# A change to a kernel

A Trainium2 kernel in raw Bass. Each change is traced through the code before it is run; then its result is given, and at the end why.

## The inputs

From the reference program:

~~~python
kernel_name = 'mk_adaln_d1_jaxref_r8_e9f245'
_drawn_inputs = setup_inputs
def setup_inputs(seed: int=0):
    np.random.seed(seed)
    _w = jnp.asarray
    def _L0_attn_setup():
        import jax, jax.numpy as jnp
        import numpy as np
        B, T, D, H = (2, 256, 128, 16)
        DH = D // H
        key = jax.random.key(seed)
        k1, k2, k3 = jax.random.split(key, 3)
        x = jax.random.normal(k1, (B, T, D), dtype=jnp.float32)
        Wqkv = jax.random.normal(k2, (D, 3 * D), dtype=jnp.float32) * (1.0 / np.sqrt(D))
        Wproj = jax.random.normal(k3, (D, D), dtype=jnp.float32) * (1.0 / np.sqrt(D))
        return {'x': x, 'Wqkv': Wqkv, 'Wproj': Wproj}
    _L0_attn_in = _L0_attn_setup()
    def _L0_ffn_setup():
        import jax, jax.numpy as jnp
        import numpy as np
        B, T, D, DFF, E = (4, 256, 128, 512, 8)
        key = jax.random.key(seed)
        ks = jax.random.split(key, 4)
        s_in = 1.0 / np.sqrt(D)
        s_ff = 1.0 / np.sqrt(DFF)
        return {'x': jax.random.normal(ks[0], (B, T, D), dtype=jnp.float32), 'gate_W': jax.random.normal(ks[1], (D, E), dtype=jnp.float32) * s_in, 'gate_b': jnp.zeros((E,), dtype=jnp.float32), 'W1': jax.random.normal(ks[2], (E, D, DFF), dtype=jnp.float32) * s_in, 'b1': jnp.zeros((E, DFF), dtype=jnp.float32), 'W2': jax.random.normal(ks[3], (E, DFF, D), dtype=jnp.float32) * s_ff, 'b2': jnp.zeros((E, D), dtype=jnp.float32)}
    _L0_ffn_in = _L0_ffn_setup()
    _L0_c = _w((lambda *s: np.random.randn(*s).astype(np.float32) * 0.05)(16, 128))
    _L0_wmod = _w((lambda *s: np.random.randn(*s).astype(np.float32) * 0.05)(128, 6 * 128) * 128 ** (-0.5))
    _d = {'L0_attn_x': _L0_attn_in['x'], 'L0_attn_Wqkv': _L0_attn_in['Wqkv'], 'L0_attn_Wproj': _L0_attn_in['Wproj'], 'L0_ffn_gate_W': _L0_ffn_in['gate_W'], 'L0_ffn_gate_b': _L0_ffn_in['gate_b'], 'L0_ffn_W1': _L0_ffn_in['W1'], 'L0_ffn_b1': _L0_ffn_in['b1'], 'L0_ffn_W2': _L0_ffn_in['W2'], 'L0_ffn_b2': _L0_ffn_in['b2'], 'L0_c': _L0_c, 'L0_wmod': _L0_wmod}
    _x0 = _d['L0_attn_x']
    _d['L0_attn_x'] = jax.random.normal(jax.random.fold_in(jax.random.key(seed), 1), (16, 512, 128), dtype=_x0.dtype)
    del _x0
    return _d
def setup_inputs(seed=0):
    import zlib
    import numpy as np
    out = dict(_drawn_inputs(seed))
    spreads = {'L0_ffn_gate_b': (0.0, 0.1), 'L0_ffn_b1': (0.0, 0.483), 'L0_ffn_b2': (0.0, 0.333)}
    factors = {}
    for name, (base, spread) in spreads.items():
        noise = np.random.default_rng([zlib.crc32(name.encode()), seed]).standard_normal(out[name].shape)
        drawn = base * np.exp(spread * noise) if base else spread * noise
        out[name] = jnp.asarray(drawn.astype(out[name].dtype))
    for name, factor in factors.items():
        out[name] = (out[name] * factor).astype(out[name].dtype)
    return out
~~~

## The kernel

This version passes the check below. Parts that the changes do not touch are left out, as marked.

~~~python
from contextlib import ExitStack
import concourse.bass as bass
from concourse import mybir
ALU = mybir.AluOpType
ACT = mybir.ActivationFunctionType
F32 = mybir.dt.float32
BF16 = mybir.dt.bfloat16
I32 = mybir.dt.int32
U32 = mybir.dt.uint32
AX_X = mybir.AxisListType.X
P = 128
PARTS = 3
NEG = -1e30
BANK = 512
EPS = 1e-5
SLOTS = 40
GROUP_SLOTS = 10
PE_XT, PE_Q, PE_K, PE_V = 8, 11, 16, 17
PE_AT, PE_PROJ, PE_H2T, PE_LOGIT, PE_LOGIT_T, PE_RANK = 14, 19, 31, 33, 35, 38
PE_MAX_T = (29, 6)
PV_SLOTS = (4, 6, 8, 9)
def block_kernel(nc, x, Wqkv, Wproj, gate_W, gate_b, W1, b1, W2, b2, c, wmod, out):
    NB, T, D = x.shape
    E = gate_W.shape[1]
    DFF = W1.shape[2]
    H = 16
    DH = D // H
    NT = T // P
    NG = H // 4
    N = NB * T
    SCALE = float(DH) ** -0.5
    ROWS = PARTS * PARTS * DH
    ROWS_MAX = ROWS + PARTS
    CAP = N + P
    SPARE = E * CAP
    RW = 388
    IDX = 3 * D
    TILES = N // P + E
    FC = DFF // P
    RING = 8
    NO_TOKEN = float(2 * N)
    assert T == BANK and D == P and NT == 4 and NG == 4 and NB % 2 == 0 and NB >= 8 and TILES % RING == 0
    parts_d = nc.dram_tensor("parts_d", [2, PARTS, DH, H, T], BF16).ap()
    mod_d = nc.dram_tensor("mod_d", [NB, 4, D], F32).ap()
    rows_d = nc.dram_tensor("rows_d", [E * CAP + P, RW], F32).ap()
    b1_d = nc.dram_tensor("b1_d", [PARTS, E * DFF], BF16).ap()
    b2_d = nc.dram_tensor("b2_d", [PARTS, E * D], BF16).ap()
    ctx = ExitStack()
    with ctx:
        def sb(name, shape, dt=F32):
            return ctx.enter_context(nc.sbuf_tensor(name, shape, dt))
        def psum(name, shape, dt=F32):
            return ctx.enter_context(nc.psum_tensor(name, shape, dt))
        def sem(name):
            return ctx.enter_context(nc.semaphore(name))
# ... lines 56 to 63 left out
        before = sb("before", [P, P], BF16)
# ... lines 65 to 73 left out
        half = sb("half", [P, NT])
# ... lines 75 to 84 left out
        NBIAS = (E * DFF + E * D) // P
# ... lines 86 to 103 left out
        HH = H // 2
# ... lines 105 to 168 left out
        names = """passed const_done ident_done gate_w_zero w_loaded c_loaded c_exp_done silu_done cT_ready cT_done
            modps_ready modn_done modT_ready modT_done modout_done mod_stored bias_loaded bias_step
            bias_stored bias_rows_loaded stacks_ones vaug_ones pv_zero setup_dve
            pad_done wffn_loaded""".split()
        names += """x_loaded ln1_stat ln1_mv rstd1_add rstd1_done xhat_done xT_ready hT_done qk_ready qk_copied
            r1_done qm_done ql_done v_ready v_copied""".split()
        names += """sn_ready sn_read rmax_done neg_hi neg_rest neg_mid neg_done maxT_ready neg_copied
            """.split()
        names += """st_ready exp_done masked pv_ready pv_copied pvT_ready rsum_done pvn_done""".split()
        names += """res_loaded wpg_done aT_ready aT_copied proj_ready x1_done ln2_stat ln2_mv rstd2_add rstd2_done
            xhat2_done h2m_done h2_done h2T_ready h2T_copied lgT_ready lgT_copied lg_ready lg_read lmax_done
            first_done fmax_done onehot_done rank_ready posm_done posm_sel pos_done base_done pos_u_done idx_moved
# ... lines 181 to 183 left out
        S = {n: sem(n) for n in names}
# ... lines 185 to 190 left out
        def after(eng, name, per, b, k):
            s = S[name] if isinstance(name, str) else name
            v = per * b + k
            if isinstance(v, int) and v <= 0:
                return
            eng.wait_ge(s, v)
        def stand(eng):
            eng.sem_inc(S["passed"], 1)
        def after_scatter(eng, b, par):
            after(eng, scattered[par], 32, b - par, 64)
        STACK_DMAS = 4
        block = ctx.enter_context(nc.Block())
        def steps(eng, step):
            for s in range(6):
                step(s, s % 2, s < NB, 1 <= s <= NB, s >= 2, s >= 3)
            with eng.Fori(3, NB // 2) as i:
                step(2 * i, 0, True, True, True, True)
                step(2 * i + 1, 1, True, True, True, True)
            for s in range(NB, NB + 3):
                step(s, s % 2, False, s <= NB, s <= NB + 1, True)
        @block.sync
        def _(sp):
# ... lines 213 to 235 left out
            sp.wait_ge(S["mod_stored"], 16)
            def step(s, p, qkv, mx, soft, close):
                b = s
                if not isinstance(s, int) or s + 1 < NB:
# ... lines 240 to 243 left out
                if soft:
                    load_max(s - 2, p, 1)
                if qkv:
                    for i in range(2):
                        for g in range(NG):
                            after(sp, stack_loaded[g], 16 * STACK_DMAS, b - 1, 16 * STACK_DMAS) if i == 0 else None
                        after(sp, "ql_done", 2, b, i + 1)
                        for j in range(PARTS):
# ... lines 252 to 255 left out
                for g in range(NG):
                    if g == NG - 1 and mx:
                            load_max(s - 1, 1 - p, 0)
                    if qkv:
                        after(sp, "st_ready", SLOTS, b - 2, GROUP_SLOTS * (g + 1))
                        q_d = parts_d[0].rearrange("i d h n -> (i d) (h n)")[:, 4 * g * T:4 * (g + 1) * T]
# ... lines 262 to 283 left out
            def load_max(b, par, half):
                after(sp, "neg_copied", 2, b, half + 1)
                sp.dma_start(qst[par][ROWS:ROWS_MAX, HH * half:HH * (half + 1), :], neg_T[:, :])\
                    .then_inc(max_loaded[half], 16)
            def xt_d(b):
                return x[b].rearrange("(t p) d -> p t d", p=P)
            def mod_row(b):
                return mod_d[b]
            sp.dma_start(w1[:, :].rearrange("p (e f) -> p e f", e=E), W1.rearrange("e p f -> p e f"))\
                .then_inc(S["wffn_loaded"], 16)
# ... lines 294 to 311 left out
            def load(k, r):
                if not isinstance(k, int):
                    after(sp, "y_done", 1, k, 1 - RING)
                    after(sp, "idx_done", 1, k, 1 - RING)
                row = sp.value_load(t_row_i[0:1, bass.ds(k, 1)], min_val=0, max_val=SPARE)
                sp.dma_start(rows[r], rows_d[bass.ds(row, P), :]).then_inc(row_loaded[r], 16)
# ... lines 318 to 323 left out
        def _(pool):
# ... lines 325 to 367 left out
            def rstd(mv, var, r, add, done, b):
                g.tensor_tensor(var[:, :], mv[:, :, 1], eps[:, :], op=ALU.add).then_inc(S[add], 1)
                after(pool, add, 1, b, 1)
                g.tensor_tensor(r[:, :], var[:, :], half[:, :], op=ALU.pow).then_inc(S[done], 1)
            def split(b, i):
                after(pool, "qk_copied", 4, b, 2 * i + 2)
                g.tensor_tensor(qk_r[:, i, :], qk_f[:, i, :], qk_parts[:, i, 0, :], op=ALU.subtract)\
                    .then_inc(S["r1_done"], 1)
            def split_last(b, i):
                after(pool, "qm_done", 2, b, i + 1)
                g.tensor_tensor(qk_parts[:, i, 2, :], qk_r[:, i, :], qk_parts[:, i, 1, :], op=ALU.subtract)\
                    .then_inc(S["ql_done"], 1)
            def mask(b, pair):
                after(pool, "exp_done", SLOTS, b, 5 * (pair + 1))
                stand(pool)
                v = probs[pair // 2 % 2][:, 5 * (pair % 2):5 * (pair % 2) + 5, :]
                for blocks, n in ((v[:, 0:4:2, 0:P], (2, 1)),
                                  (v[:, 1:5:2, 0:2 * P].rearrange("p a (b n) -> p a b n", b=2), (2, 2)),
                                  (v[:, 4, :].rearrange("p (a n) -> p a n", a=2)[:, :, 0:P], (2, 1))):
                    pat = [[0, n[0]], [0, n[1]], [1, P]] if n[1] > 1 else [[0, n[0]], [1, P]]
                    last = g.affine_select(out=blocks, in_=blocks, compare_op=ALU.is_ge, fill=0.0, base=0,
                                           pattern=pat, channel_multiplier=-1)
                last.then_inc(S["masked"], 1)
            def step(s, p, qkv, mx, soft, close):
                for q in range(SLOTS):
                    if soft and q % 5 == 1 and q > 1:
                        mask(s - 2, q // 5 - 1)
                    if qkv and q == 2:
                        after(pool, "ln1_mv", NT, s, NT)
                        after(pool, "xhat_done", NT, s - 1, NT)
                        rstd(mv1, var1, rstd1, "rstd1_add", "rstd1_done", s)
                    if close and q == 3:
                        b = s - 3
                        after(pool, "res_loaded", 48, b, 48)
                        after(pool, "proj_ready", 1, b - 1, 1)
                        g.tensor_tensor(wpg[:, :], wproj[:, :], modb[:, 1 - p, 0, :], op=ALU.mult)\
                            .then_inc(S["wpg_done"], 1)
                        after_scatter(pool, b - 2, 1 - p)
                        stand(pool)
                        col = pack[1 - p][:, :, IDX:IDX + 1]
                        g.tensor_scalar(col, col, float(2 * T), None, op0=ALU.add).then_inc(S["idx_moved"], 1)
                    if qkv and q == PE_Q + 3:
                        split(s, 0)
                    if qkv and q == PE_Q + 5:
                        split_last(s, 0)
                    if qkv and q == PE_K + 3:
                        split(s, 1)
                    if qkv and q == PE_K + 5:
                        split_last(s, 1)
                    if close and q == PE_PROJ + 5:
                        after(pool, "ln2_mv", NT, s - 3, NT)
                        after(pool, "xhat2_done", NT, s - 4, NT)
                        rstd(mv2, var2, rstd2, "rstd2_add", "rstd2_done", s - 3)
                    if close and q == PE_PROJ + 8:
                        b = s - 3
                        mb = modb[:, 1 - p, :, :]
                        after(pool, "xhat2_done", NT, b, NT)
                        g.tensor_tensor(h2m[:, :, :], xhat2[:, :, :],
                                        mb[:, 1, :].unsqueeze(1).to_broadcast([P, NT, D]), op=ALU.mult)\
                            .then_inc(S["h2m_done"], 1)
                        after(pool, "h2m_done", 1, b, 1)
                        g.tensor_tensor(pack[1 - p][:, :, 0:D], h2m[:, :, :],
                                        mb[:, 2, :].unsqueeze(1).to_broadcast([P, NT, D]), op=ALU.add)\
                            .then_inc(S["h2_done"], 1)
                if soft:
                    mask(s - 2, 7)
                if close:
                    b = s - 3
                    after(pool, "pos_u_done", 1, b, 1)
# ... lines 437 to 440 left out
                    for t in range(NT):
                        g.indirect_dma_start(
                            out=rows_d, out_offset=bass.IndirectOffsetOnAxis(ap=pos_u[:, 1 - p, t:t + 1], axis=0),
                            in_=pack[1 - p][:, t, :], in_offset=None, bounds_check=E * CAP - 1, oob_is_err=False)\
                            .then_inc(scattered[1 - p], 16)
            steps(pool, step)
            def store(k, r, n):
                after(pool, row_loaded[r], 16, n, 16)
                after(pool, out_stored[r], 16, n - 1, 16)
                stand(pool)
                g.tensor_copy(idx_u[:, r:r + 1], rows[r][:, IDX:IDX + 1]).then_inc(S["idx_done"], 1)
                pool.wait_ge(S["idx_done"], k + 1)
                pool.wait_ge(S["y_done"], k + 1)
                stand(pool)
                g.indirect_dma_start(
                    out=out.rearrange("b t d -> (b t) d"),
                    out_offset=bass.IndirectOffsetOnAxis(ap=idx_u[:, r:r + 1], axis=0),
                    in_=y_b[r], in_offset=None, bounds_check=N - 1, oob_is_err=False).then_inc(out_stored[r], 16)
            for r in range(RING):
                store(r, r, 0)
# ... lines 461 to 466 left out
        def _(act):
# ... lines 468 to 471 left out
            def copy_out(dst, src, name):
                a.activation(dst, src, ACT.Copy).then_inc(S[name], 1)
            def exp(b, q):
                gr = q // GROUP_SLOTS
                if q % GROUP_SLOTS == 0:
                    after(act, "pv_ready", NG, b, gr - 1)
                after(act, "st_ready", SLOTS, b, q + 1)
                a.activation(probs[gr % 2][:, q % GROUP_SLOTS, :], st_ps[:, q % 2, :], ACT.Exp, scale=SCALE)\
                    .then_inc(S["exp_done"], 1)
            def pv_copy(b, gr):
                after(act, "pv_ready", NG, b, gr + 1)
                after(act, "pvT_ready", NG, b, gr - 1)
                copy_out(pvs[:, gr % 2, :], pv_ps[:, :], "pv_copied")
            def step(s, p, qkv, mx, soft, close):
                for q in range(SLOTS):
                    if close and q == 0:
                        pv_copy(s - 3, 2)
                    if close and q == 10:
                        pv_copy(s - 3, 3)
                    if soft and q == 20:
                        pv_copy(s - 2, 0)
                    if soft and q == 30:
                        pv_copy(s - 2, 1)
                    if qkv and q == PE_XT + 1:
                        after(act, "xT_ready", 1, s, 1)
                        after(act, "v_ready", 1, s - 2, 1)
                        a.activation(hT[:, p, :], m0_ps[:, :], ACT.Identity, bias=modT[:, 0, bass.ds(s, 1)],
                                     scale=modT[:, 1, bass.ds(s, 1)]).then_inc(S["hT_done"], 1)
                    for i, at in ((0, PE_Q + 1), (1, PE_K + 1)):
                        if qkv and q == at:
                            after(act, "qk_ready", 2, s, i + 1)
                            copy_out(qk_f[:, i, :], m0_ps[:, :], "qk_copied")
                        if qkv and q == at + 1:
                            after(act, parts_stored[i], 16 * PARTS, s - 1, 16 * PARTS)
                            copy_out(qk_parts[:, i, 0, :], m0_ps[:, :], "qk_copied")
                    if mx and q == PE_V + 2:
                        b = s - 1
                        after(act, "v_ready", 1, b, 1)
                        after(act, "pv_ready", NG, b - 2, NG)
                        a.activation(vaug[1 - p][:, :, :, 0:DH],
                                     m1_ps[:, :].rearrange("p (t h d) -> p t h d", t=NT, h=H), ACT.Copy)\
                            .then_inc(S["v_copied"], 1)
                    for half, there, b in ((0, mx, s - 1), (1, soft, s - 2)):
                        if there and q == PE_MAX_T[half] + 1 + (half == 0):
                            after(act, "maxT_ready", 2, b, half + 1)
                            after(act, max_loaded[1 - half], 16, b - (1 - half), 16)
                            copy_out(neg_T[:, :], m1_ps[0:PARTS * HH, :].bitcast(BF16)[:, 0:T], "neg_copied")
                    if close and q == PE_AT + 1:
                        after(act, "aT_ready", 1, s - 3, 1)
                        after(act, "proj_ready", 1, s - 4, 1)
                        copy_out(attnT[:, :], m0_ps[:, :], "aT_copied")
                    if close and q == PE_H2T + 1:
                        after(act, "h2T_ready", 1, s - 3, 1)
                        after(act, "lgT_ready", 1, s - 4, 1)
                        copy_out(h2T[:, :], m0_ps[:, :], "h2T_copied")
                    if close and q == PE_LOGIT + 1:
                        after(act, "lgT_ready", 1, s - 3, 1)
                        after(act, "lg_ready", 1, s - 4, 1)
                        copy_out(logitT[:, :], m0_ps[:, 0:P], "lgT_copied")
                    if soft:
                        exp(s - 2, q)
            steps(act, step)
            def gelu(k, r):
                act.wait_ge(S["hB_ready"], k + 1)
                if not (isinstance(k, int) and k < 2):
                    after(act, "gT_ready", 1, k, -1)
                a.activation(hg[r], h_ps[:, r, :], ACT.Gelu).then_inc(S["gelu_done"], 1)
# ... lines 539 to 544 left out
        def _(pe):
            t_ = nc.tensor
            def mm(o, l, r, start=True, stop=True):
                return t_.matmul(o, l, r, start=start, stop=stop, skip_group_check=True)
            pe.wait_ge(S["const_done"], 16)
            pe.wait_ge(S["silu_done"], 1)
# ... lines 551 to 563 left out
            def sn_unit(b, par, u):
# ... lines 565 to 568 left out
                o = sn_ps[:, u % 3, :]
                parts = {0: [(0, 3, 0)], 1: [(0, 0, 0), (0, 2, P)], 2: [(1, 3, 0)], 3: [(1, 0, 0), (1, 2, P)],
                         4: [(0, 1, 0), (1, 1, 2 * P)]}[k]
                for hd, t, col in parts:
                    h = 2 * pair + hd
                    mm(o[:, col:col + (t + 1) * P], qst[par][0:ROWS, h, t * P:(t + 1) * P],
# ... lines 575 to 577 left out
            def st_unit(b, par, u):
# ... lines 579 to 582 left out
                o = st_ps[:, u % 2, :]
                parts = {0: [(0, 0, 0)], 1: [(0, 3, 0), (0, 1, P)], 2: [(1, 0, 0)], 3: [(1, 3, 0), (1, 1, P)],
                         4: [(0, 2, 0), (1, 2, 2 * P)]}[k]
                for hd, t, col in parts:
                    h = 2 * pair + hd
                    last = mm(o[:, col:col + T - t * P], kst[par][0:ROWS_MAX, h, t * P:(t + 1) * P],
                              qst[par][0:ROWS_MAX, h, t * P:T])
                last.then_inc(S["st_ready"], 1)
            def pv(b, par, gr, j):
                if j == 0:
                    after(pe, "masked", H // 2, b, 2 * gr + 2)
                    after(pe, "pv_copied", NG, b, gr)
                    after(pe, "v_copied", 1, b, 1)
                for hd in range(4):
                    base_u, X = 5 * (hd // 2), hd % 2
                    u, col = {0: (2 * X, 0), 1: (2 * X + 1, P), 2: (4, 2 * P * X), 3: (2 * X + 1, 0)}[j]
                    last = mm(pv_ps[32 * hd:32 * hd + DH + 1, j * P:T], vaug[par][:, j, 4 * gr + hd, :],
                              probs[gr % 2][:, base_u + u, col:col + T - j * P], start=j == 0, stop=j == NT - 1)
                if j == NT - 1:
                    last.then_inc(S["pv_ready"], 1)
            def pv_transpose(b, gr):
                after(pe, "pv_copied", NG, b, gr + 1)
                for t in range(NT):
                    last = t_.transpose(m1_ps[:, t * P:(t + 1) * P], pvs[:, gr % 2, t * P:(t + 1) * P], ident[:, :])
                last.then_inc(S["pvT_ready"], 1)
            def four_transposes(ps, src, name):
                for t in range(NT):
                    last = t_.transpose(ps[:, t * P:(t + 1) * P], src[:, t, :], ident[:, :])
                last.then_inc(S[name], 1)
            def step(s, p, qkv, mx, soft, close):
                for q in range(SLOTS):
                    later = not isinstance(s, int)
                    if close and q == 2:
                        after(pe, "pvn_done", NG, s - 3, 2)
                        pv_transpose(s - 3, 2)
                    if close and q == 12:
                        if later or s - 2 < NB:
                            after(pe, "neg_copied", 2, s - 2, 2)
                        after(pe, "pvn_done", NG, s - 3, 3)
                        pv_transpose(s - 3, 3)
                    if soft and q == 22:
                        if later or s - 1 < NB:
                            after(pe, "v_copied", 1, s - 1, 1)
                        after(pe, "neg_copied", 2, s - 2, 2)
                        after(pe, "pvn_done", NG, s - 3, NG)
                        pv_transpose(s - 2, 0)
                    if soft and q == 32:
                        if later or s - 1 < NB:
                            after(pe, "neg_copied", 2, s - 1, 1)
                        after(pe, "pvn_done", NG, s - 2, 1)
                        pv_transpose(s - 2, 1)
                    if qkv and q == PE_XT:
                        after(pe, "xhat_done", NT, s, NT)
                        after(pe, "qk_copied", 4, s - 1, 4)
                        after(pe, "base_done", 1, s - 4, 1)
                        four_transposes(m0_ps, xhat, "xT_ready")
                    for i, at in ((0, PE_Q), (1, PE_K)):
                        if qkv and q == at:
                            after(pe, "hT_done", 1, s, 1)
                            after(pe, "qk_copied", 4, s, 2 * i)
                            if i == 1:
                                after(pe, "aT_copied", 1, s - 3, 1)
                            mm(m0_ps[:, :], wqkv[:, i * D:(i + 1) * D], hT[:, p, :]).then_inc(S["qk_ready"], 1)
                    if mx and q == PE_V:
                        after(pe, "hT_done", 1, s - 1, 1)
                        after(pe, "neg_copied", 2, s - 2, 2)
                        after(pe, "pvn_done", NG, s - 3, NG)
                        for t in range(NT):
                            last = mm(m1_ps[:, t * P:(t + 1) * P], hT[:, 1 - p, t * P:(t + 1) * P],
                                      wqkv[:, 2 * D:3 * D])
                        last.then_inc(S["v_ready"], 1)
                    for half, there, b in ((0, mx, s - 1), (1, soft, s - 2)):
                        if there and q == PE_MAX_T[half]:
                            if half == 0:
                                after(pe, "v_copied", 1, b, 1)
                                after(pe, "pvn_done", NG, b - 1, 1)
                            else:
                                after(pe, "neg_copied", 2, b, 1)
                                after(pe, "pvn_done", NG, b - 1, 3)
                            after(pe, "neg_done", 2, b, half + 1)
                            for t in range(NT):
                                last = t_.transpose(
                                    m1_ps[0:PARTS * HH, :].bitcast(BF16)[:, t * P:(t + 1) * P],
                                    neg_parts[:, half, t, :, :].rearrange("p i h -> p (i h)"), ident_b[:, :])
                            last.then_inc(S["maxT_ready"], 1)
                    if close:
                        b = s - 3
                        if q == PE_AT:
                            after(pe, "pvn_done", NG, b, NG)
                            if qkv:
                                after(pe, "qk_copied", 4, s, 2)
                            else:
                                after(pe, "base_done", 1, b - 1, 1)
                            four_transposes(m0_ps, attn[:, :, :, :].rearrange("p t h d -> p t (h d)"), "aT_ready")
                        if q == PE_PROJ:
                            after(pe, "aT_copied", 1, b, 1)
                            after(pe, "wpg_done", 1, b, 1)
                            if qkv:
                                after(pe, "qk_copied", 4, s, 4)
                            for t in range(NT):
                                last = mm(m0_ps[:, t * P:(t + 1) * P], attnT[:, t * P:(t + 1) * P], wpg[:, :])
                            last.then_inc(S["proj_ready"], 1)
                        if q == PE_H2T:
                            after(pe, "x1_done", 1, b, 1)
                            after(pe, "h2_done", 1, b, 1)
                            four_transposes(m0_ps, pack[1 - p][:, :, 0:D], "h2T_ready")
                        if q == PE_LOGIT:
                            after(pe, "h2T_copied", 1, b, 1)
                            for t in range(NT):
                                last = mm(m0_ps[32 * t:32 * t + 32, 0:P], gate_w[:, :], h2T[:, t * P:(t + 1) * P])
                            last.then_inc(S["lgT_ready"], 1)
                        if q == PE_LOGIT_T:
                            after(pe, "lgT_copied", 1, b, 1)
                            t_.transpose(m0_ps[:, 0:P], logitT[:, :], ident[:, :]).then_inc(S["lg_ready"], 1)
                        if q == PE_RANK:
                            after(pe, "onehot_done", 1, b, 1)
                            after(pe, "lg_read", 1, b, 1)
                            for t in range(NT + 1):
                                o = m0_ps[:, t * E:(t + 1) * E]
                                for u in range(min(t, NT)):
# ... lines 703 to 705 left out
                            last.then_inc(S["rank_ready"], 1)
                    if mx:
                        sn_unit(s - 1, 1 - p, q)
                    if soft:
                        st_unit(s - 2, p, q)
                    if q % GROUP_SLOTS in PV_SLOTS:
                        j = PV_SLOTS.index(q % GROUP_SLOTS)
                        gr = q // GROUP_SLOTS - 1
                        if gr < 0 and close:
                            pv(s - 3, 1 - p, 3, j)
                        if gr >= 0 and soft:
# ... lines 717 to 721 left out
            def load_expert(k):
                return pe.value_load(t_e_i[0:1, bass.ds(k, 1)], min_val=0, max_val=E - 1)
            def turn(k, rb, n):
                r = rb % 2
                after(pe, row_loaded[rb], 16, n, 16)
                if not (isinstance(k, int) and k < 2):
                    after(pe, "tB_copied", 1, k, -1)
                t_.transpose(hT_ps[r][:, 0:P], rows[rb][:, 0:D], ident[:, :]).then_inc(S["tB_ready"], 1)
            def up(k, r):
                e = load_expert(k)
                if not (isinstance(k, int) and k < 2):
                    after(pe, "gelu_done", 1, k, -1)
                mm(h_ps[:, r, :], ones3[:, :], b1p[:, bass.ds(e * DFF, DFF)], stop=False)
                after(pe, "tB_copied", 1, k, 1)
                mm(h_ps[:, r, :], h2T_b[r], w1[:, bass.ds(e * DFF, DFF)], start=False).then_inc(S["hB_ready"], 1)
            def turn_hidden(k, r):
                after(pe, "gelu_done", 1, k, 1)
                if not (isinstance(k, int) and k < 2):
                    after(pe, "gT_copied", 1, k, -1)
                for f in range(FC):
                    last = t_.transpose(gT_ps[:, r, f * P:(f + 1) * P], hg[r][:, f * P:(f + 1) * P], ident[:, :])
                last.then_inc(S["gT_ready"], 1)
            def down(k, r):
                e = load_expert(k)
                if not (isinstance(k, int) and k < 2):
                    after(pe, "ygb_done", 1, k, -1)
                mm(y_ps[r][:, 0:D], ones3[:, :], b2p[:, bass.ds(e * D, D)], stop=False)
                after(pe, "gT_copied", 1, k, 1)
                for f in range(FC):
                    last = mm(y_ps[r][:, 0:D], hgT[r][:, f * P:(f + 1) * P],
                              w2[:, bass.ds(e * (FC * D) + f * D, D)], start=False, stop=f == FC - 1)
                last.then_inc(S["yB_ready"], 1)
# ... lines 754 to 774 left out
        def _(dve):
            v = nc.vector
            dve.wait_ge(S["c_exp_done"], 1)
            dve.wait_ge(S["c_loaded"], 32)
            v.tensor_scalar(c_exp[:, :], c_exp[:, :], 1.0, None, op0=ALU.add).then_inc(S["setup_dve"], 1)
            dve.wait_ge(S["setup_dve"], 1)
            v.reciprocal(c_exp[:, :], c_exp[:, :]).then_inc(S["setup_dve"], 1)
            dve.wait_ge(S["setup_dve"], 2)
            v.tensor_tensor(c_silu[:, :], c_in[:, :], c_exp[:, :], op=ALU.mult).then_inc(S["silu_done"], 1)
            dve.wait_ge(S["cT_ready"], 1)
            v.tensor_copy(c_T[:, :], m0_ps[:, 0:NB]).then_inc(S["cT_done"], 1)
# ... lines 786 to 792 left out
            dve.wait_ge(S["modT_done"], 1)
            v.tensor_scalar(modT[:, 1, :], modT[:, 1, :], 1.0, None, op0=ALU.add).then_inc(S["modT_done"], 1)
            v.memset(pv_ps[:, :], 0.0).then_inc(S["pv_zero"], 1)
            dve.wait_ge(S["modn_done"], 2)
            n0 = 2
            for src, dst in ((2, 0), (5, 3)):
                v.tensor_scalar(mod_t0[:, :], mod_n[:, src, :], 0.0, 2.0, op0=ALU.is_ge, op1=ALU.mult)\
                    .then_inc(S["setup_dve"], 1)
                v.scalar_tensor_tensor(out=mod_t1[:, :], in0=mod_n[:, src, :], scalar=-1.0, in1=mod_n[:, src, :],
                                       op0=ALU.mult, op1=ALU.max).then_inc(S["setup_dve"], 1)
                n0 += 2
                dve.wait_ge(S["setup_dve"], n0)
                v.tensor_scalar(mod_t1[:, :], mod_t1[:, :], 0.25, None, op0=ALU.max).then_inc(S["setup_dve"], 1)
                n0 += 1
                dve.wait_ge(S["setup_dve"], n0)
                v.scalar_tensor_tensor(out=mod_out[:, dst, :], in0=mod_t0[:, :], scalar=-1.0, in1=mod_t1[:, :],
                                       op0=ALU.add, op1=ALU.mult).then_inc(S["setup_dve"], 1)
                n0 += 1
                dve.wait_ge(S["setup_dve"], n0)
            v.tensor_scalar(mod_out[:, 1, :], mod_n[:, 4, :], 1.0, None, op0=ALU.add).then_inc(S["setup_dve"], 1)
            v.tensor_copy(mod_out[:, 2, :], mod_n[:, 3, :]).then_inc(S["setup_dve"], 1)
            dve.wait_ge(S["setup_dve"], n0 + 2)
# ... lines 815 to 817 left out
            dve.wait_ge(S["bias_step"], 1)
            v.tensor_tensor(bias_r[:, :], bias_in[:, :], bias_parts[:, 0, :], op=ALU.subtract)\
                .then_inc(S["bias_step"], 1)
            dve.wait_ge(S["bias_step"], 2)
            v.tensor_copy(bias_parts[:, 1, :], bias_r[:, :]).then_inc(S["bias_step"], 1)
            dve.wait_ge(S["bias_step"], 3)
            v.tensor_tensor(bias_parts[:, 2, :], bias_r[:, :], bias_parts[:, 1, :], op=ALU.subtract)\
                .then_inc(S["bias_step"], 2)
            dve.wait_ge(S["const_done"], 16)
            dve.wait_ge(S["w_loaded"], 64)
            def layer_stats(src, tiles, stats, stat):
                for t in tiles:
                    v.bn_stats(stats[:, t, :], src(t)).then_inc(S[stat], 1)
            def layer_mv(stats, mv, stat, mvd, b):
                after(dve, stat, NT, b, NT)
                stand(dve)
                for t in range(NT):
                    v.bn_aggr(mv[:, t, :], stats[:, t, :]).then_inc(S[mvd], 1)
            def normalise(dst, src, tiles, mv, r, name):
                for t in tiles:
                    v.tensor_scalar(dst[:, t, :], src(t), mv[:, t, 0:1], r[:, t:t + 1],
                                    op0=ALU.subtract, op1=ALU.mult).then_inc(S[name], 1)
            def divide(b, gr):
                after(dve, "pvT_ready", NG, b, gr + 1)
                m = m1_ps[:, :].rearrange("p (t h d) -> p t h d", t=NT, h=4)
                v.reciprocal(rsum[:, :, :], m[:, :, :, DH]).then_inc(S["rsum_done"], 1)
                after(dve, "rsum_done", NG, b, gr + 1)
                if gr == 0:
                    after(dve, "aT_ready", 1, b - 1, 1)
                v.tensor_tensor(attn[:, :, 4 * gr:4 * gr + 4, :], m[:, :, :, 0:DH],
                                rsum[:, :, :].unsqueeze(3).to_broadcast([P, NT, 4, DH]), op=ALU.mult)\
                    .then_inc(S["pvn_done"], 1)
            def row_maxima(b, half):
                after(dve, "sn_read", 2 * SLOTS, b, SLOTS * (half + 1))
                by_head = rmax[:, :, HH * half:HH * (half + 1)].rearrange("p t (a x) -> p t a x", x=2)
                bm = bmax[:, 4 * half:4 * half + 4, :, :]
                v.tensor_reduce(by_head[:, 3, :, :], bm[:, :, 0:4:2, :], axis=AX_X, op=ALU.max)\
                    .then_inc(S["rmax_done"], 1)
                v.tensor_reduce(by_head[:, 2, :, :], bm[:, :, 1:5:2, 1:4], axis=AX_X, op=ALU.max)\
                    .then_inc(S["rmax_done"], 1)
                v.tensor_reduce(by_head[:, 1, :, :], bm[:, :, 4, :].rearrange("p a (x k) -> p a x k", x=2),
                                axis=AX_X, op=ALU.max).then_inc(S["rmax_done"], 1)
                v.tensor_copy(by_head[:, 0, :, :], bm[:, :, 1:5:2, 0]).then_inc(S["rmax_done"], 1)
            def negate(b, half):
                m, r, parts = rmax[:, :, HH * half:HH * (half + 1)], neg_r[:, half, :, :], neg_parts[:, half, :, :, :]
                after(dve, "rmax_done", 8, b, 4 * half + 4)
                after(dve, "maxT_ready", 2, b - 1, half + 1)
                v.tensor_scalar(parts[:, :, 0, :], m, -1.0, None, op0=ALU.mult).then_inc(S["neg_hi"], 1)
                after(dve, "neg_hi", 2, b, half + 1)
                v.scalar_tensor_tensor(out=r, in0=m, scalar=-1.0, in1=parts[:, :, 0, :],
                                       op0=ALU.mult, op1=ALU.subtract).then_inc(S["neg_rest"], 1)
                after(dve, "neg_rest", 2, b, half + 1)
                v.tensor_copy(parts[:, :, 1, :], r).then_inc(S["neg_mid"], 1)
                after(dve, "neg_mid", 2, b, half + 1)
                v.tensor_tensor(parts[:, :, 2, :], r, parts[:, :, 1, :], op=ALU.subtract)\
                    .then_inc(S["neg_done"], 1)
            def choose(b):
                after(dve, "lg_ready", 1, b, 1)
                m = m0_ps[:, 0:P].rearrange("p (t e) -> p t e", t=NT)[:, :, 0:E]
                v.tensor_tensor(logit[:, :, :], m, gate_bias[:, :].unsqueeze(1).to_broadcast([P, NT, E]), op=ALU.add)\
                    .then_inc(S["lg_read"], 1)
                after(dve, "lg_read", 1, b, 1)
                v.tensor_reduce(lmax[:, :], logit[:, :, :], axis=AX_X, op=ALU.max).then_inc(S["lmax_done"], 1)
                after(dve, "lmax_done", 1, b, 1)
                v.tensor_tensor(first[:, :, :], logit[:, :, :], lmax[:, :].unsqueeze(2).to_broadcast([P, NT, E]),
                                op=ALU.is_ge).then_inc(S["first_done"], 1)
                after(dve, "first_done", 2, b, 1)
                v.tensor_tensor(first[:, :, :], first[:, :, :], rank_of_e[:, :].unsqueeze(1).to_broadcast([P, NT, E]),
                                op=ALU.mult).then_inc(S["first_done"], 1)
                after(dve, "first_done", 2, b, 2)
                v.tensor_reduce(fmax[:, :], first[:, :, :], axis=AX_X, op=ALU.max).then_inc(S["fmax_done"], 1)
                after(dve, "fmax_done", 1, b, 1)
                after(dve, "rank_ready", 1, b - 1, 1)
                v.tensor_tensor(onehot[:, :, :], rank_of_e[:, :].unsqueeze(1).to_broadcast([P, NT, E]),
                                fmax[:, :].unsqueeze(2).to_broadcast([P, NT, E]), op=ALU.is_equal)\
                    .then_inc(S["onehot_done"], 1)
            def place(b, par):
                after(dve, "rank_ready", 1, b, 1)
                m = m0_ps[:, 0:(NT + 1) * E].rearrange("p (t e) -> p t e", t=NT + 1)
                after(dve, "base_done", 1, b - 1, 1)
                v.tensor_tensor(posm[:, :, :], m[:, 0:NT, :], base[:, :].unsqueeze(1).to_broadcast([P, NT, E]),
                                op=ALU.add).then_inc(S["posm_done"], 1)
                after(dve, "posm_done", 1, b, 1)
                v.tensor_tensor(base[:, :], m[:, NT, :], base[:, :], op=ALU.add).then_inc(S["base_done"], 1)
                v.tensor_tensor(posm[:, :, :], posm[:, :, :], onehot[:, :, :], op=ALU.mult).then_inc(S["posm_sel"], 1)
                after(dve, "posm_sel", 1, b, 1)
                v.tensor_reduce(pos[:, :], posm[:, :, :], axis=AX_X, op=ALU.add).then_inc(S["pos_done"], 1)
                after(dve, "pos_done", 1, b, 1)
                after_scatter(dve, b - 2, par)
                v.tensor_copy(pos_u[:, par, :], pos[:, :]).then_inc(S["pos_u_done"], 1)
            def step(s, p, qkv, mx, soft, close):
# ... lines 909 to 911 left out
                for q in range(SLOTS):
                    if qkv and q == 0:
                        after(dve, "x_loaded", 16, s, 16)
                        after(dve, "rstd1_add", 1, s - 1, 1)
                    if qkv and q < 2:
                        layer_stats(xs, (2 * q, 2 * q + 1), stats1, "ln1_stat")
                    if qkv and q == 2:
                        layer_mv(stats1, mv1, "ln1_stat", "ln1_mv", s)
                    if qkv and q == 5:
                        after(dve, "rstd1_done", 1, s, 1)
                        after(dve, "xT_ready", 1, s - 1, 1)
                    if qkv and q in (5, 6):
                        normalise(xhat, xs, (2 * q - 10, 2 * q - 9), mv1, rstd1, "xhat_done")
                    for i, at in ((0, PE_Q + 4), (1, PE_K + 4)):
                        if qkv and q == at:
                            after(dve, "r1_done", 2, s, i + 1)
                            v.tensor_copy(qk_parts[:, i, 1, :], qk_r[:, i, :]).then_inc(S["qm_done"], 1)
                    if q % GROUP_SLOTS == 3:
                        gr = (q // GROUP_SLOTS - 2) % NG
                        if gr >= 2 and close:
                            divide(b, gr)
                        if gr < 2 and soft:
                            divide(s - 2, gr)
                    if close and q == PE_PROJ + 1:
                        after(dve, "proj_ready", 1, b, 1)
                        after(dve, "res_loaded", 48, b, 48)
                        after_scatter(dve, b - 2, 1 - p)
                        v.tensor_tensor(pack[1 - p][:, :, D:2 * D], m0_ps[:, :].rearrange("p (t d) -> p t d", t=NT),
                                        xres[:, 1 - p, :, :], op=ALU.add).then_inc(S["x1_done"], 1)
                    if close and q == PE_PROJ + 2:
                        after(dve, "x1_done", 1, b, 1)
                        after(dve, "rstd2_add", 1, b - 1, 1)
                    if close and q in (PE_PROJ + 2, PE_PROJ + 3):
                        t = 2 * (q - PE_PROJ - 2)
                        layer_stats(x1s, (t, t + 1), stats2, "ln2_stat")
                    if close and q == PE_PROJ + 4:
                        layer_mv(stats2, mv2, "ln2_stat", "ln2_mv", b)
                    if close and q == PE_PROJ + 6:
                        after(dve, "rstd2_done", 1, b, 1)
                        after(dve, "h2m_done", 1, b - 1, 1)
                    if close and q in (PE_PROJ + 6, PE_PROJ + 7):
                        t = 2 * (q - PE_PROJ - 6)
                        normalise(xhat2, x1s, (t, t + 1), mv2, rstd2, "xhat2_done")
                    if mx:
                        after(dve, "sn_ready", SLOTS, s - 1, q + 1)
                        v.tensor_reduce(bmax[:, q // 5, q % 5, :],
                                        sn_ps[:, q % 3, :].rearrange("p (k n) -> p k n", k=4),
                                        axis=AX_X, op=ALU.max).then_inc(S["sn_read"], 2)
                    for half, there, mb in ((0, mx, s - 1), (1, soft, s - 2)):
                        if there and q == PE_MAX_T[half] - 5:
                            row_maxima(mb, half)
                        if there and q == PE_MAX_T[half] - 2:
                            negate(mb, half)
                    if close and q == PE_LOGIT_T + 1:
                        choose(b)
                    if close and q == PE_RANK + 1:
                        place(b, 1 - p)
            steps(dve, step)
            dve.wait_ge(S["base_done"], NB)
            dve.wait_ge(S["const_done"], 16)
            n = [0]
            def link(ins):
                n[0] += 1
                ins.then_inc(S["tab_step"], 1)
                dve.wait_ge(S["tab_step"], n[0])
            v.tensor_copy(base_i[:, :], base[0:1, :]).then_inc(S["base_i_done"], 1)
            link(v.tensor_tensor(cnt[:, :], base[0:1, :], e_cap[:, :], op=ALU.subtract))
            link(v.tensor_tensor(nt_cmp[:, :, :], cnt[:, :].unsqueeze(2).to_broadcast([1, E, N // P]),
                                 m_128[:, :].unsqueeze(1).to_broadcast([1, E, N // P]), op=ALU.is_gt))
            link(v.tensor_reduce(nt_e[:, :], nt_cmp[:, :, :], axis=AX_X, op=ALU.add))
            link(v.tensor_tensor(nt_m[:, :, :], low_e[:, :, :], nt_e[:, :].unsqueeze(1).to_broadcast([1, E, E]),
                                 op=ALU.mult))
            link(v.tensor_reduce(nt_end[:, :], nt_m[:, :, :], axis=AX_X, op=ALU.add))
            link(v.tensor_tensor(t_ge[:, :, :], t_iota[:, :].unsqueeze(2).to_broadcast([1, TILES, E]),
                                 nt_end[:, :].unsqueeze(1).to_broadcast([1, TILES, E]), op=ALU.is_ge))
            link(v.tensor_tensor(t_gn[:, :, :], t_ge[:, :, :], nt_e[:, :].unsqueeze(1).to_broadcast([1, TILES, E]),
                                 op=ALU.mult))
            link(v.tensor_reduce(t_e[:, :], t_ge[:, :, :], axis=AX_X, op=ALU.add))
            link(v.tensor_reduce(t_b[:, :], t_gn[:, :, :], axis=AX_X, op=ALU.add))
            link(v.tensor_tensor(t_row[:, :], t_iota[:, :], t_b[:, :], op=ALU.subtract))
            link(v.tensor_scalar(t_row[:, :], t_row[:, :], float(P), None, op0=ALU.mult))
            link(v.scalar_tensor_tensor(out=t_row1[:, :], in0=t_e[:, :], scalar=float(CAP), in1=t_row[:, :],
                                        op0=ALU.mult, op1=ALU.add))
            link(v.tensor_scalar(t_row_i[:, :], t_row1[:, :], float(SPARE), None, op0=ALU.min))
            link(v.tensor_scalar(t_e_i[:, :], t_e[:, :], float(E - 1), None, op0=ALU.min))
            v.tensor_copy(t_b[:, :], t_e[:, :]).then_inc(S["tab_done"], 1)
            def tile_in(k, r):
                dve.wait_ge(S["tB_ready"], k + 1)
                if not (isinstance(k, int) and k < 2):
                    after(dve, "hB_ready", 1, k, -1)
                v.tensor_copy(h2T_b[r], hT_ps[r][:, 0:P]).then_inc(S["tB_copied"], 1)
            def tile_hidden(k, r):
                dve.wait_ge(S["gT_ready"], k + 1)
                if not (isinstance(k, int) and k < 2):
                    after(dve, "yB_ready", 1, k, -1)
                v.tensor_copy(hgT[r], gT_ps[:, r, :]).then_inc(S["gT_copied"], 1)
            def tile_close(k, rb, n):
                r = rb % 2
                dve.wait_ge(S["yB_ready"], k + 1)
                after(dve, row_loaded[rb], 16, n, 16)
                v.tensor_tensor(ygb[r], y_ps[r][:, 0:D], rows[rb][:, 2 * D:3 * D], op=ALU.mult)\
                    .then_inc(S["ygb_done"], 1)
                dve.wait_ge(S["ygb_done"], k + 1)
                if not (isinstance(n, int) and n == 0):
                    after(dve, out_stored[rb], 16, n - 1, 16)
                v.tensor_tensor(y_b[rb], ygb[r], rows[rb][:, D:2 * D], op=ALU.add).then_inc(S["y_done"], 1)
# ... lines 1018 to 1032 left out
_INS = ["L0_attn_x", "L0_attn_Wqkv", "L0_attn_Wproj", "L0_ffn_gate_W", "L0_ffn_gate_b", "L0_ffn_W1", "L0_ffn_b1",
        "L0_ffn_W2", "L0_ffn_b2", "L0_c", "L0_wmod"]
def kernel(**inputs):
# ... lines 1036 to 1041 left out
    for name in _INS:
        a = _np.ascontiguousarray(inputs[name])
        arrays[f"in_{name}_dram"] = a
        args.append(nc.dram_tensor(f"in_{name}_dram", a.shape, _mybir.dt.from_np(a.dtype), kind="ExternalInput").ap())
    shape = inputs["L0_attn_x"].shape
    args.append(nc.dram_tensor("out_0_dram", shape, F32, kind="ExternalOutput").ap())
    block_kernel(nc, *args)
    r = _run(nc, [arrays], core_ids=[0])
    return r.results[0]["out_0_dram"]
~~~

## The check

Each version is built for the chip and then run in the instruction-level simulator with its race detector on. The run must end, and the outputs must be finite and agree with the reference within bounds. A version can fail by a data race, a semaphore race, a deadlock, NaN or inf, wrong values, a read of memory that it has not written, or a refusal by the build. The simulator fills memory that was never written with NaN and refuses most reads of bytes that still belong to an earlier tile. The race detector takes semaphore waits and drains, with what follows from them, as order. Queue order serves between TensorE's matmuls and transposes, except in the row-tile case below; on another engine it does not order a compute instruction's write after an earlier compute instruction's read, whatever the distance. It also counts as data races, when nothing orders them, two engines on one PSUM bank and 32-partition quadrant, reads included; two matmuls from different row tiles of one tiling mode into one bank and quadrant; and two Pool instructions in which different Q7 cores both read or both write the same 16 partitions, the cores being counted from each operand's start partition. A wait on an engine's compute instruction covers its earlier compute instructions. Most reads of SBUF or PSUM bytes last written under another tensor's name are refused, padding included.

## Change 1, to the kernel above

~~~diff
--- before.py
+++ after.py
@@ -15,9 +15,9 @@
 EPS = 1e-5
 SLOTS = 40
 GROUP_SLOTS = 10
-PE_XT, PE_Q, PE_K, PE_V = 8, 11, 16, 17
-PE_AT, PE_PROJ, PE_H2T, PE_LOGIT, PE_LOGIT_T, PE_RANK = 14, 19, 31, 33, 35, 38
-PE_MAX_T = (29, 6)
+PE_XT, PE_Q, PE_K, PE_V = 8, 10, 13, 18
+PE_AT, PE_PROJ, PE_H2T, PE_LOGIT, PE_LOGIT_T, PE_RANK = 16, 19, 31, 33, 35, 39
+PE_MAX_T = (28, 7)
 PV_SLOTS = (4, 6, 8, 9)
 def block_kernel(nc, x, Wqkv, Wproj, gate_W, gate_b, W1, b1, W2, b2, c, wmod, out):
     NB, T, D = x.shape
@@ -504,7 +504,7 @@
                         if qkv and q == at + 1:
                             after(act, parts_stored[i], 16 * PARTS, s - 1, 16 * PARTS)
                             copy_out(qk_parts[:, i, 0, :], m0_ps[:, :], "qk_copied")
-                    if mx and q == PE_V + 2:
+                    if mx and q == PE_V + 1:
                         b = s - 1
                         after(act, "v_ready", 1, b, 1)
                         after(act, "pv_ready", NG, b - 2, NG)
@@ -512,7 +512,7 @@
                                      m1_ps[:, :].rearrange("p (t h d) -> p t h d", t=NT, h=H), ACT.Copy)\
                             .then_inc(S["v_copied"], 1)
                     for half, there, b in ((0, mx, s - 1), (1, soft, s - 2)):
-                        if there and q == PE_MAX_T[half] + 1 + (half == 0):
+                        if there and q == PE_MAX_T[half] + 1:
                             after(act, "maxT_ready", 2, b, half + 1)
                             after(act, max_loaded[1 - half], 16, b - (1 - half), 16)
                             copy_out(neg_T[:, :], m1_ps[0:PARTS * HH, :].bitcast(BF16)[:, 0:T], "neg_copied")
@@ -640,8 +640,6 @@
                         if qkv and q == at:
                             after(pe, "hT_done", 1, s, 1)
                             after(pe, "qk_copied", 4, s, 2 * i)
-                            if i == 1:
-                                after(pe, "aT_copied", 1, s - 3, 1)
                             mm(m0_ps[:, :], wqkv[:, i * D:(i + 1) * D], hT[:, p, :]).then_inc(S["qk_ready"], 1)
                     if mx and q == PE_V:
                         after(pe, "hT_done", 1, s - 1, 1)
@@ -670,15 +668,13 @@
                         if q == PE_AT:
                             after(pe, "pvn_done", NG, b, NG)
                             if qkv:
-                                after(pe, "qk_copied", 4, s, 2)
+                                after(pe, "qk_copied", 4, s, 4)
                             else:
                                 after(pe, "base_done", 1, b - 1, 1)
                             four_transposes(m0_ps, attn[:, :, :, :].rearrange("p t h d -> p t (h d)"), "aT_ready")
                         if q == PE_PROJ:
                             after(pe, "aT_copied", 1, b, 1)
                             after(pe, "wpg_done", 1, b, 1)
-                            if qkv:
-                                after(pe, "qk_copied", 4, s, 4)
                             for t in range(NT):
                                 last = mm(m0_ps[:, t * P:(t + 1) * P], attnT[:, t * P:(t + 1) * P], wpg[:, :])
                             last.then_inc(S["proj_ready"], 1)
@@ -858,14 +854,16 @@
                 v.tensor_reduce(by_head[:, 1, :, :], bm[:, :, 4, :].rearrange("p a (x k) -> p a x k", x=2),
                                 axis=AX_X, op=ALU.max).then_inc(S["rmax_done"], 1)
                 v.tensor_copy(by_head[:, 0, :, :], bm[:, :, 1:5:2, 0]).then_inc(S["rmax_done"], 1)
-            def negate(b, half):
+            def negate(b, half, first_two):
                 m, r, parts = rmax[:, :, HH * half:HH * (half + 1)], neg_r[:, half, :, :], neg_parts[:, half, :, :, :]
-                after(dve, "rmax_done", 8, b, 4 * half + 4)
-                after(dve, "maxT_ready", 2, b - 1, half + 1)
-                v.tensor_scalar(parts[:, :, 0, :], m, -1.0, None, op0=ALU.mult).then_inc(S["neg_hi"], 1)
-                after(dve, "neg_hi", 2, b, half + 1)
-                v.scalar_tensor_tensor(out=r, in0=m, scalar=-1.0, in1=parts[:, :, 0, :],
-                                       op0=ALU.mult, op1=ALU.subtract).then_inc(S["neg_rest"], 1)
+                if first_two:
+                    after(dve, "rmax_done", 8, b, 4 * half + 4)
+                    after(dve, "maxT_ready", 2, b - 1, half + 1)
+                    v.tensor_scalar(parts[:, :, 0, :], m, -1.0, None, op0=ALU.mult).then_inc(S["neg_hi"], 1)
+                    after(dve, "neg_hi", 2, b, half + 1)
+                    v.scalar_tensor_tensor(out=r, in0=m, scalar=-1.0, in1=parts[:, :, 0, :],
+                                           op0=ALU.mult, op1=ALU.subtract).then_inc(S["neg_rest"], 1)
+                    return
                 after(dve, "neg_rest", 2, b, half + 1)
                 v.tensor_copy(parts[:, :, 1, :], r).then_inc(S["neg_mid"], 1)
                 after(dve, "neg_mid", 2, b, half + 1)
@@ -958,10 +956,10 @@
                                         sn_ps[:, q % 3, :].rearrange("p (k n) -> p k n", k=4),
                                         axis=AX_X, op=ALU.max).then_inc(S["sn_read"], 2)
                     for half, there, mb in ((0, mx, s - 1), (1, soft, s - 2)):
-                        if there and q == PE_MAX_T[half] - 5:
+                        if there and q == PE_MAX_T[half] - 6:
                             row_maxima(mb, half)
-                        if there and q == PE_MAX_T[half] - 2:
-                            negate(mb, half)
+                        if there and q in (PE_MAX_T[half] - 4, PE_MAX_T[half] - 3):
+                            negate(mb, half, q == PE_MAX_T[half] - 4)
                     if close and q == PE_LOGIT_T + 1:
                         choose(b)
                     if close and q == PE_RANK + 1:
~~~

### Trace

1. The hunks in order.
 - Constants: Q moves 11 to 10, K 16 to 13, V 17 to 18, AT 14 to 16, RANK 38 to 39, and MAX_T (29, 6) to (28, 7). They place PE work on `m0_ps` and `m1_ps` and the dependent work of ACT, DVE and Pool.
 - ACT's `v_copied` copy goes from `PE_V + 2` to `PE_V + 1`, both 19.
 - ACT's `neg_copied` copy uses `+ 1` for both halves: slots 29 and 8.
 - K loses its wait on `aT_copied`.
 - AT waits for `qk_copied` 4 instead of 2, and PROJ loses its `qk_copied` wait.
 - `negate` is split into two calls: `neg_hi` and `neg_rest`, then `neg_mid` and `neg_done`.
 - `row_maxima` is called at MAX_T - 6, and `negate` at MAX_T - 4 and MAX_T - 3.

2. `m0_ps` on PE in a middle step s=6 now runs XT 8, Q 10, K 13, AT 16, PROJ 19, H2T 31, LOGIT 33, LOGIT_T 35, RANK 39. Can Q overwrite the transposes before ACT reads them? Q waits `after(pe, "hT_done", 1, s, 1)`, value 7, incremented by the activation that reads `m0_ps`. K waits `qk_copied` 4*6+2=26, so both reads of Q's result are complete.

3. Does K's lost `aT_copied` wait expose anything? AT of the same step formerly preceded K; now it follows. At s=6 the preceding AT belongs to step 5, b=2. Its copy preceded PROJ 5 by that step's `aT_copied` wait, and XT 6 waits `base_done` of b=2, later in the same chain. K is therefore not writing over an unread AT. AT itself waits `qk_copied` 28, so K's two copies are finished; PROJ waits `aT_copied`, which follows AT. The removed PROJ wait is covered by that chain.

4. `m1_ps` on PE runs 2, MAX_T[1] 7, 12, V 18, 22, MAX_T[0] 28, 32.
 - At 7 the wait is `pvn_done` for b-1 with k=3, with b=s-2. DVE's `divide(b, 2)` at slot 3 supplies it, from the transpose at 2.
 - At 12 PE waits both maxima copies of s-2; ACT makes the second at 8.
 - V waits `pvn_done` 4*(s-3)+4, supplied by `divide` at 13.
 - The transpose at 22 waits `v_copied`, made at 19.
 - MAX_T[0] waits `pvn_done` of b-1=s-2 with k=1, supplied at 23. The one at 32 waits `neg_copied`, made at 29.
 No new unordered PSUM bank access appears here.

5. Does the split `negate` keep its order? For half 0, `row_maxima` runs at 22 and needs `sn_read` for units 0 to 19; the DVE has issued through 22 by then. The calls are at 24 and 25. For half 1 they are at 3 and 4, with `row_maxima` at 1. Half 1 reads `bmax[:, 4:8]`, while slots 0 and 1 of the next step write `bmax[:, 0]`, which is disjoint. The second call begins with `after(dve, "neg_rest", 2, b, half + 1)`, and that increment is in the first call, earlier on the same queue. The transposes at 28 and 7 wait `neg_done`. All of this stays satisfiable.

6. Pool and DVE around Q and K: `split` at 13 and 16, `qm_done` at 14 and 17, `split_last` at 15 and 18. ACT's copies are at 11, 12, 14 and 15. `split(s, 1)` needs `qk_copied` 4, supplied by ACT at slots 14 and 15. DVE at 17 needs `r1_done` 2*s+2, from Pool at 16. Each wait points to work placed no later, so no cycle comes from this group.

7. RANK is now 39. Which slots follow it? PE's loop is `for q in range(SLOTS):` with `SLOTS = 40`, so q runs 0 to 39 and RANK itself is still issued. It waits `onehot_done` from `choose` at `PE_LOGIT_T + 1` = 36 and increments `rank_ready`.
 The DVE consumer is guarded by `if close and q == PE_RANK + 1:`, now q == 40. The DVE loop is also `for q in range(SLOTS):`, last q = 39. Before the change the guard was 39 and was met once per closing step. Now it is met in no step: not in the unrolled 0 to 5, not in the `Fori` steps, not in 16 to 18.

8. Is `place` reached some other way? After its guarded call the body ends and `steps(dve, step)` follows; the omitted lines 909 to 911 precede the q loop. `place` holds the printed increments of `posm_done`, `base_done`, `posm_sel`, `pos_done` and `pos_u_done`, so those semaphores stay at 0 on the printed lines.

9. The first waiter, with numbers: step s=3 has close true and b=0. Pool finishes its slots and reaches `after(pool, "pos_u_done", 1, b, 1)`, value 1*0+1 = 1. The semaphore is 0, so Pool stops. The first scatter of `pack` is never issued.
 PE goes on to s=4. At q=8 it reaches `after(pe, "base_done", 1, s - 4, 1)`, value 1, and stops too. ACT at s=4, q=9 wants `xT_ready` 5, which that stopped transpose would raise. DVE eventually needs PE or Pool work, and would in any case meet `dve.wait_ge(S["base_done"], NB)`, value 16. The cause is a missing producer, so no schedule avoids it.

10. Could something be reported before that? In step 3, RANK's output in `m0_ps` is simply left unread, and PE cannot overwrite it because XT of step 4 is blocked. No consumer of `pos_u` runs, since Pool is blocked ahead of the indirect DMA, so no unwritten index is read. Steps 2 to 6 left no unordered pair for steps 0 to 3. The left-out bodies of `sn_unit` and `st_unit` are untouched by the diff.

11. Weighing: the m0 and m1 reordering and the split `negate` hold by their waits. The certain fault is the guard at slot 40 in a 40-slot loop: Pool waits for `pos_u_done` 1 from step 3, and PE for `base_done` 1 in step 4. The forecast is a hang in simulation, ahead of any comparison of values.

Verdict before the run: it deadlocks (chance of passing: 2 in 100).

### Result

The version deadlocked.

~~~text
DeadlockException: Deadlock detected!
simulate(): machine quiescent with 6 timeline(s) still parked — deadlock:
  The program has branches, so an instruction said to be still to come may never run.
  Core 0: PL is stuck at I-1205 (EventSemaphore, just before kernel.py:442): pos_u_done (Sem186) is 0 and must be >= 1. Nothing found on this core adds to it.
  Core 0: PE is stuck at I-4466 (EventSemaphore, just before kernel.py:610): xhat_done (Sem131) is 16 and must be >= 20. DVE I-9299 (TensorScalarPtr, kernel.py:834) would add 1, but comes 1 instruction after I-9298, where DVE is stuck; 15 more instructions would add to it.
  Core 0: DVE is stuck at I-9298 (EventSemaphore, just before kernel.py:834): rstd1_done (Sem130) is 4 and must be >= 5. PL I-1223 (TensorTensor, kernel.py:371) would add 1, but comes 12 instructions after I-1205, where PL is stuck; 3 more instructions would add to it.
  Core 0: ACT is stuck at I-2322 (Activation, kernel.py:479): st_ready (Sem150) is 88 and must be >= 89. PE I-4478 (Matmult, kernel.py:548) would add 1, but comes 10 instructions after I-4466, where PE is stuck; 231 more instructions would add to it.
  Core 0: SP is stuck at I-234 (DMACopy, kernel.py:252): ql_done (Sem138) is 8 and must be >= 9. PL I-1242 (TensorTensor, kernel.py:378) would add 1, but comes 26 instructions after I-1205, where PL is stuck; 7 more instructions would add to it.
~~~

## Trying a fix

Steps 7 to 9 found this fault: with PE_RANK 39, `place` needs slot 40. Pool's `pos_u_done` 0 of 1 is the root. PE (`xhat_done` 16 of 20) trails DVE, and DVE's `rstd1_done` 4 of 5 trails Pool. A repair must keep PE_RANK + 1 below SLOTS; 38 does.

~~~diff
--- before.py
+++ after.py
@@ -17,5 +17,5 @@
 GROUP_SLOTS = 10
 PE_XT, PE_Q, PE_K, PE_V = 8, 10, 13, 18
-PE_AT, PE_PROJ, PE_H2T, PE_LOGIT, PE_LOGIT_T, PE_RANK = 16, 19, 31, 33, 35, 39
+PE_AT, PE_PROJ, PE_H2T, PE_LOGIT, PE_LOGIT_T, PE_RANK = 16, 19, 31, 33, 35, 38
 PE_MAX_T = (28, 7)
 PV_SLOTS = (4, 6, 8, 9)
~~~

At 38 the guard of `place` is met at slot 39, after `choose` at 36, so `base_done` and `pos_u_done` rise once per closing step, as in the passing kernel. The other moves stay. The risk is a race that the hang hid from step 4 on: K without its `aT_copied` wait leans on `base_done` before XT, and AT leans on `qk_copied` 4. Both chains hold on the printed lines, as do the `m1_ps` waits, so a pass is likely. Chance of passing: 92 in 100.

The patched version passed the check.

The run confirms that a slot inside the loop brings `place` back; it was not run on a chip. The patch cures the fault. It gives up one part of the change, RANK at slot 39. Calling `place` at `q == PE_RANK` with RANK kept at 39 was another place to mend. So "must keep PE_RANK + 1 below SLOTS" is too strict: what a repair must keep is a call of `place` that every closing step reaches. The other hunks passed together with it, and none was tested alone.

## Why change 1 failed

The deciding rule comes from the code and the message: a wait needs a producer that is issued, and an instruction behind a guard that no slot meets is never issued. Before the change `PE_RANK + 1` was 39, the last slot of `range(SLOTS)`, and that alone kept `place` in the program.

A chip would be harmed too (not run): the Trainium skill's page on debugging hangs lists an unsatisfiable semaphore wait as a cause of kernel hangs.

The trace in hindsight. The forecast of the trace was right. Step 7 decided it, by evaluating the guard as q == 40 against a last slot of 39; step 9 named the `pos_u_done` wait that the message reports.

Step 9 is false at "At q=8 it reaches `after(pe, "base_done", 1, s - 4, 1)`": the `xhat_done` wait comes first, and PE stops there. It is also false at "ACT at s=4, q=9 wants `xT_ready` 5": ACT stops at q = 8, on `st_ready`.

Step 11 repeats the first error in "PE for `base_done` 1 in step 4".

The patched version keeps every other move of the change, so its pass bears out what steps 2 to 6 found, for the simulator only.

To carry over. When a slot constant moves in a schedule unrolled over a fixed slot count, evaluate every guard written as that constant plus an offset, on all engines, and check that it still falls within `range(SLOTS)`. Work whose guard falls outside vanishes silently, and its waiters remain.
